# A change to a kernel

A Trainium2 kernel in raw Bass. Each change is traced through the code before it is run; then its result is given, and at the end why.

## The inputs

From the reference program:

~~~python
kernel_name = 'mk_xattn_seq_d2_seqx_r4_4c130d'
~~~

The reference program's inputs, by name, type and shape:

~~~text
x: float32 [4, 512, 512]
ctx_2048: float32 [4, 512, 512]
L0_xattn_ln1_w: float32 [512]
L0_xattn_ln1_b: float32 [512]
L0_xattn_ln2_w: float32 [512]
L0_xattn_ln2_b: float32 [512]
L0_xattn_maa_x: float32 [512]
L0_xattn_maa_w1: float32 [512, 160]
L0_xattn_maa_w2: float32 [5, 32, 512]
L0_xattn_maa_stack: float32 [5, 512]
L0_xattn_time_decay: float32 [512]
L0_xattn_decay_w1: float32 [512, 64]
L0_xattn_decay_w2: float32 [64, 512]
L0_xattn_faaaa: float32 [32, 16]
L0_xattn_Wr: float32 [512, 512]
L0_xattn_Wk: float32 [512, 512]
L0_xattn_Wv: float32 [512, 512]
L0_xattn_Wg: float32 [512, 512]
L0_xattn_Wo: float32 [512, 512]
L0_xattn_gn_w: float32 [512]
L0_xattn_gn_b: float32 [512]
L0_xattn_ffn_maa_k: float32 [512]
L0_xattn_ffn_maa_r: float32 [512]
L0_xattn_ffn_Wk: float32 [512, 512]
L0_xattn_ffn_Wr: float32 [512, 512]
L0_xattn_ffn_Wv: float32 [512, 512]
L1_xattn_ln1_w: float32 [512]
L1_xattn_ln1_b: float32 [512]
L1_xattn_ln2_w: float32 [512]
L1_xattn_ln2_b: float32 [512]
L1_xattn_maa_x: float32 [512]
L1_xattn_maa_w: float32 [512]
L1_xattn_maa_k: float32 [512]
L1_xattn_maa_v: float32 [512]
L1_xattn_maa_r: float32 [512]
L1_xattn_maa_g: float32 [512]
L1_xattn_maa_w1: float32 [512, 160]
L1_xattn_maa_w2: float32 [5, 32, 512]
L1_xattn_time_decay: float32 [512]
L1_xattn_decay_w1: float32 [512, 64]
L1_xattn_decay_w2: float32 [64, 512]
L1_xattn_faaaa: float32 [32, 16, 1]
L1_xattn_Wr: float32 [512, 512]
L1_xattn_Wk: float32 [512, 512]
L1_xattn_Wv: float32 [512, 512]
L1_xattn_Wg: float32 [512, 512]
L1_xattn_Wo: float32 [512, 512]
L1_xattn_gn_w: float32 [512]
L1_xattn_gn_b: float32 [512]
L1_xattn_fmaa_k: float32 [512]
L1_xattn_fmaa_r: float32 [512]
L1_xattn_fWk: float32 [512, 512]
L1_xattn_fWr: float32 [512, 512]
L1_xattn_fWv: float32 [512, 512]
~~~

## The kernel

This version passes the check below. Parts that the changes do not touch are left out, as marked.

~~~python
import numpy as np
import concourse.bass as bass
from concourse import mybir
from contextlib import ExitStack
F32 = mybir.dt.float32
ALU = mybir.AluOpType
ACT = mybir.ActivationFunctionType
P = 128
LAYERS, B, T, C = 2, 4, 512, 512
H, S = 32, 16
CT, TT = C // P, T // P
DM, DD, NF = 32, 64, 5
EPS = 1e-5
VG = 4
GROUPS = S // VG
SLOTS = 3
NGROUP = CT * GROUPS
BW, BK, BR, BV, BG = range(NF)
LN1W, LN1B, MAAX, MAAW, MAAK, MAAR, MAAV, MAAG, TDECAY, UBONUS = range(10)
NVA = 10
MAA = {BW: MAAW, BK: MAAK, BR: MAAR, BV: MAAV, BG: MAAG}
GNW, GNB, LN2W, LN2B, FMK, FMR = range(6)
NVF = 6
WK, WR, WV, WG = range(4)
WO, FK, FR, FV = range(4)
IDENT, HMEAN, CENTRE, HONES, REDUCE = 0, 1, 2, 3, 4
NCONST = REDUCE + S
WORK = 4
MIX_ORDER = [(f, c) for f in (BW, BV, BK, BR, BG) for c in range(CT)]
def mix_jobs(*branches):
    return [("mix", f, c) for f in branches for c in range(CT)]
JOBS = [("maa_hidden", 0), ("maa_hidden", 1)]
JOBS += mix_jobs(BW, BV) + [("decay_hidden",)] + mix_jobs(BK) + [("w", 0), ("v", 0)]
JOBS += mix_jobs(BR) + [("k", 0)] + mix_jobs(BG) + [("r", 0)]
for _c in range(1, CT):
    JOBS += [("w", _c), ("v", _c), ("k", _c), ("r", _c)] + [("g", _c - 2)] * (_c > 1)
# ... lines 37 to 43 left out
BANK = {job: i % WORK for i, job in enumerate(JOBS)}
TURN = {job: i // WORK for i, job in enumerate(JOBS)}
PER_BANK = [sum(BANK[j] == b for j in JOBS) for b in range(WORK)]
class Flag:
    def __init__(self, sem, per, primed=0):
        self.sem, self.per, self.primed = sem, per, primed
    def wait(self, engine, it, n):
        engine.wait_ge(self.sem, it * self.per + (n + self.primed))
def build(nc, x, weights_a, weights_f, maa_w1, maa_w2, decay_w1, decay_w2, vectors_a, vectors_f, prev, s0, consts, out):
    ctx = ExitStack()
    with ctx:
        def sb(name, shape):
            return ctx.enter_context(nc.sbuf_tensor(name, shape, F32))
        def flag(name, per=1, primed=0):
            return Flag(ctx.enter_context(nc.semaphore(name)), per, primed)
        wa = sb("wa", [P, 4, CT, C])
        wf = sb("wf", [P, 4, CT, C])
        mw1 = sb("mw1", [P, CT, NF * DM])
        mw2 = sb("mw2", [P, 2, C])
        dw1 = sb("dw1", [P, CT, DD])
        dw2 = sb("dw2", [DD, C])
        va = sb("va", [P, NVA, CT])
        vf = sb("vf", [P, NVF, CT])
        bonus = sb("bonus", [P, CT, P])
        cst = sb("cst", [P, NCONST, P])
# ... lines 69 to 72 left out
        sx = sb("sx", [P, CT, T])
        mixed = sb("mixed", [P, 4, CT, T])
        hid = sb("hid", [P, T])
        hid4 = sb("hid4", [DM, T])
        dhid = sb("dhid", [DD, T])
        kt = sb("kt", [P, 2, T])
        rt = sb("rt", [P, 2, T])
        vt = sb("vt", [P, 2, T])
        wt = sb("wt", [P, 2, T])
        ring = sb("ring", [P, SLOTS, VG, T])
        states = sb("states", [P, VG, T])
        rk = sb("rk", [P, T])
        uv = sb("uv", [P, T])
        sq = sb("sq", [P, T])
# ... lines 87 to 96 left out
        xxx = mixed[:, 0]
        SLOT = {BK: 0, BR: 1, BV: 2, BW: 3, BG: 3}
# ... lines 99 to 103 left out
        work = [ctx.enter_context(nc.psum_tensor(f"work{i}", [P, 512], F32)) for i in range(WORK)]
        py = [ctx.enter_context(nc.psum_tensor(f"py{i}", [P, 512], F32)) for i in range(2)]
        pbonus = ctx.enter_context(nc.psum_tensor("pbonus", [P, 512], F32))
        pvar = ctx.enter_context(nc.psum_tensor("pvar", [P, 512], F32))
        first = [py[0], py[1], pbonus, pvar]
        full = [flag(f"work_full{b}", PER_BANK[b]) for b in range(WORK)]
        consts_in = flag("consts_in")
        gates_passed = flag("gates_passed")
        power_ready = flag("power_ready")
        vectors_a_in = flag("vectors_a_in")
        weights_a_in = flag("weights_a_in")
        weights_f_in = flag("weights_f_in")
        batch_done = flag("batch_done", TT, primed=1)
# ... lines 117 to 127 left out
        xa_ready = flag("xa_ready", CT)
        sx_ready = flag("sx_ready", 2 * CT)
        xxx_ready = flag("xxx_ready", CT)
        hid_ready = flag("hid_ready", 2)
        dhid_ready = flag("dhid_ready")
        mterm_done = flag("mterm_done", NF * CT)
        mix_ready = flag("mix_ready", NF * CT)
        exp_done = flag("exp_done", CT)
# ... lines 136 to 141 left out
        uv_ready = flag("uv_ready", CT)
# ... lines 143 to 145 left out
        scan_done = flag("scan_done", NGROUP * VG)
        rs_ready = flag("rs_ready", NGROUP * 3)
        reduced = flag("reduced", NGROUP)
        sq_ready = flag("sq_ready", CT)
        var_ready = flag("var_ready", CT)
        yln_done = flag("yln_done", CT)
        ystd_done = flag("ystd_done", CT)
# ... lines 153 to 167 left out
        LEFT = {}
# ... lines 169 to 178 left out
            LEFT["wo", t] = xatt_ready, t + 1
            LEFT["fr", t] = rr_ready, t + 1
            LEFT["fv", t] = gated_done, t + 1
        for i in range(2):
            LEFT["maa_hidden", i] = hid_ready, i + 1
        for i, (f, c) in enumerate(MIX_ORDER):
            LEFT["mix", f, c] = mterm_done, i + 1
        LEFT["decay_hidden",] = dhid_ready, 1
        out_t = out.rearrange("b (i p) c -> b p i c", p=P)
        x_t = x.rearrange("b (i p) c -> b p i c", p=P)
        DMAS_A, DMAS_F = 4 + 4, 1 + 4
        def bank(job):
            return work[BANK[job]]
        def pass_gate(engine):
            engine.sem_inc(gates_passed.sem, 1)
        def take(engine, it, job):
            full[BANK[job]].wait(engine, it, TURN[job] + 1)
        def spread(c, v):
            rows = vt[:, c % 2]
            step = rows.ap[0][0]
            return bass.AP(rows.tensor, rows.offset + v * step, [[S * step, P // S], [0, S], [1, T]])
        block = ctx.enter_context(nc.Block())
        @block.sync
        def _(sp):
            for tile, src in ((cst, consts), (pv, prev), (st0, s0)):
                sp.dma_start(tile[:], src).then_inc(consts_in.sem, 16)
            sp.dma_start(va[:], vectors_a[0]).then_inc(vectors_a_in.sem, 16)
            with sp.Fori(0, LAYERS) as layer:
                gate_ready.wait(sp, layer * B, 0)
                pass_gate(sp)
                for tile, src in ((mw1, maa_w1), (mw2, maa_w2), (dw1, decay_w1), (dw2, decay_w2)):
                    sp.dma_start(tile[:], src[bass.ds(layer, 1)][0]).then_inc(weights_a_in.sem, 16)
                for i in (WV, WK, WR, WG):
                    sp.dma_start(wa[:, i], weights_a[bass.ds(layer, 1)][0, :, i]).then_inc(weights_a_in.sem, 16)
                batch_done.wait(sp, layer * B, 0)
                pass_gate(sp)
                sp.dma_start(vf[:], vectors_f[bass.ds(layer, 1)][0]).then_inc(weights_f_in.sem, 16)
                for i in range(4):
                    sp.dma_start(wf[:, i], weights_f[bass.ds(layer, 1)][0, :, i]).then_inc(weights_f_in.sem, 16)
                with sp.Fori(0, B) as b:
                    it = layer * B + b
                    for j in range(NGROUP):
                        c, q = j // GROUPS, j % GROUPS
                        if q == 0:
                            v_ready.wait(sp, it, c + 1)
                            pass_gate(sp)
                        if j >= SLOTS:
                            reduced.wait(sp, it, j - SLOTS + 1)
                        for i in range(VG):
                            sp.dma_start(ring[:, j % SLOTS, i], spread(c, VG * q + i)).then_inc(vb_in[j % SLOTS].sem, 16)
                gate_ready.wait(sp, layer * B + B, 0)
                pass_gate(sp)
                sp.dma_start(va[:], vectors_a[bass.ds((layer + 1) % LAYERS, 1)][0]).then_inc(vectors_a_in.sem, 16)
            sp.wait_ge(vectors_a_in.sem, 16 * (LAYERS + 1))
        @block.scalar
        def _(act):
# ... lines 235 to 237 left out
            act.wait_ge(power_ready.sem, 2)
            def leave(it, job, dst, func, done, **kw):
                take(act, it, job)
                nc.scalar.activation(dst, bank(job)[0:dst.shape[0], :], func, **kw).then_inc(done.sem, 1)
            def leave_w(it, c):
                leave(it, ("w", c), wt[:, c % 2], ACT.Exp, exp_done, bias=va[:, TDECAY, c:c + 1])
                exp_done.wait(act, it, c + 1)
                nc.scalar.activation(wt[:, c % 2], wt[:, c % 2], ACT.Exp, scale=-1.0).then_inc(w_ready.sem, 1)
            def leave_tile(it, name, c, dst, done):
                leave(it, (name, c), dst[:, c % 2], ACT.Identity, done)
            def square(it, c):
                reduced.wait(act, it, GROUPS * (c + 1))
                if c > 0:
                    var_ready.wait(act, it, c)
                nc.scalar.activation(sq[:], py[c % 2][:], ACT.Square).then_inc(sq_ready.sem, 1)
            def deviation(it, c):
                var_ready.wait(act, it, c + 1)
                if c > 0:
                    yz_done.wait(act, it, c)
                nc.scalar.activation(yn[:], pvar[:], ACT.Ln, bias=eps[:, 0:1]).then_inc(yln_done.sem, 1)
                yln_done.wait(act, it, c + 1)
                nc.scalar.activation(yn[:], yn[:], ACT.Exp, scale=-0.5).then_inc(ystd_done.sem, 1)
            def affine(it, c):
                yn_ready.wait(act, it, c + 1)
                nc.scalar.activation(yn[:], yn[:], ACT.Identity, scale=vf[:, GNW, c:c + 1],
                                     bias=vf[:, GNB, c:c + 1]).then_inc(affine_done.sem, 1)
            def xa_tiles(it, row, banks, full_of, ready, vectors, weight, bias):
                full_of(0)
                nc.scalar.copy(xa[:, :, 0], row).then_inc(prev_ready.sem, 1)
                for c in range(CT):
                    full_of(c)
                    nc.scalar.activation(xa[:, c, 1:], banks[c][:], ACT.Identity, scale=vectors[:, weight, c:c + 1],
                                         bias=vectors[:, bias, c:c + 1]).then_inc(ready.sem, 1)
            act.wait_ge(vectors_a_in.sem, 16)
            xa_tiles(0, pv[:, 0, 1], first, lambda c: act.wait_ge(first_turned.sem, c + 1), xa_ready, va, LN1W, LN1B)
            for b in range(B):
                act.dma_start(out[b], x[b]).then_inc(home.sem, 16)
            with act.Fori(0, LAYERS) as layer:
                with act.Fori(0, B) as b:
                    it = layer * B + b
                    nc.scalar.copy(srow[:], st0[:, bass.ds(b, 1)][:, 0]).then_inc(s0_ready.sem, 1)
                    leave(it, ("maa_hidden", 0), hid[:], ACT.Tanh, hid_ready)
                    leave(it, ("maa_hidden", 1), hid4[:], ACT.Tanh, hid_ready)
                    leave(it, ("decay_hidden",), dhid[:], ACT.Tanh, dhid_ready)
                    home.wait(act, it, 16 * B)
                    act.dma_start(xres[:], out_t[bass.ds(b, 1)][0]).then_inc(xres_in.sem, 16)
                    leave_w(it, 0)
                    leave_tile(it, "v", 0, vt, v_ready)
                    leave_tile(it, "k", 0, kt, k_ready)
                    leave_tile(it, "r", 0, rt, r_ready)
                    act.wait_ge(weights_f_in.sem, layer * (16 * DMAS_F) + 16 * DMAS_F)
                    for c in range(CT):
                        if c > 0:
                            square(it, c - 1)
                        if c < CT - 1:
                            if c > 0:
                                rs_ready.wait(act, it, 3 * GROUPS * c)
                            leave_w(it, c + 1)
                            leave_tile(it, "v", c + 1, vt, v_ready)
                        else:
                            leave(it, ("g", c - 1), gate[:, c - 1], ACT.Identity, gate_ready)
                        if c > 0:
# ... lines 300 to 309 left out
                            leave_tile(it, "r", c + 1, rt, r_ready)
                            if c > 0:
                                leave(it, ("g", c - 1), gate[:, c - 1], ACT.Identity, gate_ready)
                    square(it, CT - 1)
                    act.dma_start(xn, out_t[bass.ds((b + 1) % B, 1)][0]).then_inc(xn_in.sem, 16)
                    deviation(it, CT - 1)
                    affine(it, CT - 1)
# ... lines 317 to 328 left out
                    batch_done.wait(act, it, TT)
                    act.dma_start(out_t[bass.ds(b, 1)][0], xres[:]).then_inc(home.sem, 16)
            act.wait_ge(home.sem, 16 * (B + LAYERS * B))
            act.wait_ge(xn_in.sem, 16 * (1 + LAYERS * B))
        @block.gpsimd
        def _(pool):
            nc.gpsimd.memset(power[:], -0.5).then_inc(power_ready.sem, 1)
            nc.gpsimd.memset(eps[:], EPS).then_inc(power_ready.sem, 1)
            pool.wait_ge(power_ready.sem, 2)
            with pool.Fori(0, 2 * LAYERS * B + 1) as i:
                pool.wait_ge(vareps_ready.sem, i + 1)
                nc.gpsimd.tensor_tensor(rstd[:], vareps[:], power[:], ALU.pow).then_inc(rstd_done.sem, 1)
        @block.vector
        def _(dve):
            nc.vector.nop().then_inc(batch_done.sem, 1)
            nc.vector.nop().then_inc(gated_done.sem, TT)
            dve.wait_ge(consts_in.sem, 3 * 16)
            def normalise(it, half, src, dst):
                n = half * TT
                for t in range(TT):
                    if half:
                        xatt_ready.wait(dve, it, t + 1)
                    nc.vector.bn_stats(stats[:, t], src[:, t]).then_inc(stats_done.sem, 1)
                stats_done.wait(dve, it, n + TT)
                pass_gate(dve)
                for t in range(TT):
                    nc.vector.bn_aggr(mv[:, t], stats[:, t]).then_inc(moments_done.sem, 1)
                moments_done.wait(dve, it, n + TT)
                nc.vector.tensor_scalar(vareps[:], mv[:, :, 1], EPS, None, ALU.add).then_inc(vareps_ready.sem, 1)
                rstd_done.wait(dve, it, half + 1)
                for t in range(TT):
                    nc.vector.tensor_scalar(dst[:, t], src[:, t], mv[:, t, 0:1], rstd[:, t:t + 1],
                                            ALU.subtract, ALU.mult).then_inc(normed_ready.sem, 1)
            def shift(it, half, c):
                nc.vector.tensor_tensor(sx[:, c], xa[:, c, 0:T], xa[:, c, 1:], ALU.subtract).then_inc(sx_ready.sem, 1)
            def blend(dst, c, weight, done):
                nc.vector.scalar_tensor_tensor(dst[:, c], sx[:, c], weight, xa[:, c, 1:], ALU.mult, ALU.add).then_inc(done.sem, 1)
            def shift_and_blend(it, half, dst, vectors, weight, done):
                for c in range(CT + 1):
                    if c < CT:
                        (xc_ready if half else xa_ready).wait(dve, it, c + 1)
                        shift(it, half, c)
                    if c > 0:
                        sx_ready.wait(dve, it, half * CT + c)
                        blend(dst, c - 1, vectors[:, weight, c - 1:c], done)
            def mix_add(it, i):
                f, c = MIX_ORDER[i]
                mterm_done.wait(dve, it, i + 1)
                nc.vector.tensor_tensor(mixed[:, SLOT[f], c], scratch[i % 2][:], xa[:, c, 1:],
                                        ALU.add).then_inc(mix_ready.sem, 1)
            def ynorm(it, c):
                ystd_done.wait(dve, it, c + 1)
                nc.vector.tensor_tensor(yn[:], py[c % 2][:], yn[:], ALU.mult).then_inc(yn_ready.sem, 1)
            def ygate(it, c):
                affine_done.wait(dve, it, c + 1)
                gate_ready.wait(dve, it, c + 1)
                nc.vector.tensor_tensor(yg[:, c, 1:], yn[:], gate[:, c], ALU.mult).then_inc(yz_done.sem, 1)
            def ysilu(it, lo, hi):
                if lo == 0:
                    sig_ready.wait(dve, it, 1)
                yz_done.wait(dve, it, hi)
                nc.vector.tensor_tensor(yg[:, lo:hi, 1:], yg[:, lo:hi, 1:], sig[:, lo:hi], ALU.mult).then_inc(yg_ready.sem, 1)
            def group(it, j):
                c, q = j // GROUPS, j % GROUPS
                s, h = j % SLOTS, c % 2
                vb_in[s].wait(dve, it, (j // SLOTS + 1) * VG * 16)
                for i in range(2):
                    part = ring[:, s, 2 * i:2 * i + 2]
                    nc.vector.tensor_tensor(part, part, kt[:, h:h + 1].broadcast_to([P, 2, T]),
                                            ALU.mult).then_inc(kv_done.sem, 1)
                if q == 0:
                    w_ready.wait(dve, it, c + 1)
                if j > 0:
                    rs_ready.wait(dve, it, 3 * j)
                for i in range(VG):
                    kv_done.wait(dve, it, 2 * j + i // 2 + 1)
                    nc.vector.tensor_tensor_scan(states[:, i], wt[:, h], ring[:, s, i],
                                                 srow[:, c, VG * q + i:VG * q + i + 1],
                                                 ALU.mult, ALU.add).then_inc(scan_done.sem, 1)
                for i in range(2):
                    scan_done.wait(dve, it, VG * j + 2 * i + 2)
                    nc.vector.tensor_tensor(ring[:, s, 2 * i:2 * i + 2, 1:], states[:, 2 * i:2 * i + 2, 0:T - 1],
                                            rt[:, h:h + 1, 1:].broadcast_to([P, 2, T - 1]),
                                            ALU.mult).then_inc(rs_ready.sem, 1)
                nc.vector.tensor_scalar(ring[:, s, :, 0], srow[:, c, VG * q:VG * q + VG], rt[:, h, 0:1], None,
                                        ALU.mult).then_inc(rs_ready.sem, 1)
            def first_half(it):
                xn_in.wait(dve, it, 16)
                normalise(it, 0, xn, xn)
            def second_half(it):
                prev_ready.wait(dve, it, 1)
                shift_and_blend(it, 0, xxx, va, MAAX, xxx_ready)
            first_half(0)
            second_half(0)
            with dve.Fori(0, LAYERS) as layer:
# ... lines 424 to 426 left out
                with dve.Fori(0, B) as b:
                    it = layer * B + b
                    for i, (f, c) in enumerate(MIX_ORDER):
                        take(dve, it, ("mix", f, c))
                        if i >= 2:
                            mix_ready.wait(dve, it, i - 1)
                        if (f, c) == (BG, 0):
                            take(dve, it, ("decay_hidden",))
                        nc.vector.scalar_tensor_tensor(scratch[i % 2][:], bank(("mix", f, c))[:], va[:, MAA[f], c:c + 1],
                                                       sx[:, c], ALU.add, ALU.mult).then_inc(mterm_done.sem, 1)
                        if i > 0:
# ... lines 438 to 440 left out
                    for c in range(CT):
# ... lines 442 to 444 left out
                        if c == 0:
                            mix_ready.wait(dve, it, NF * CT)
                        nc.vector.tensor_tensor(rk[:], rt[:, c % 2], kt[:, c % 2], ALU.mult).then_inc(rk_ready.sem, 1)
                        group(it, GROUPS * c)
                        bonus_sum.wait(dve, it, c + 1)
                        if c > 0:
                            reduced.wait(dve, it, GROUPS * c)
                        nc.vector.tensor_tensor(uv[:], pbonus[:], vt[:, c % 2], ALU.mult).then_inc(uv_ready.sem, 1)
                        group(it, GROUPS * c + 1)
                        group(it, GROUPS * c + 2)
# ... lines 455 to 479 left out
                    for t in range(TT):
                        take(dve, it, ("fv", t))
                        rr_ready.wait(dve, it, t + 1)
                        if t >= 2:
                            batch_done.wait(dve, it, t - 1)
                        nc.vector.tensor_tensor(scratch[t % 2][:], bank(("fv", t))[:], rr[:, t], ALU.mult).then_inc(gated_done.sem, 1)
                        gated_done.wait(dve, it, t + 1)
                        nc.vector.tensor_tensor(xres[:, t], xres[:, t], scratch[t % 2][:], ALU.add).then_inc(batch_done.sem, 1)
        @block.tensor
        def _(pe):
            pe.wait_ge(consts_in.sem, 3 * 16)
            def enter(it, job):
                if TURN[job] > 0:
                    done, n = LEFT[JOBS[JOBS.index(job) - WORK]]
                    done.wait(pe, it, n)
                else:
                    name, t = [j for j in JOBS if BANK[j] == BANK[job]][-1]
                    assert name == "fv"
                    gated_done.wait(pe, it, t + 1 - TT)
            def filled(ins, job):
                ins.then_inc(full[BANK[job]].sem, 1)
            def project(it, job, weight, src, column, width=P, ready=None):
                enter(it, job)
                for i in range(CT):
                    if ready:
                        ready.wait(pe, it, i + 1)
                    ins = nc.tensor.matmul(bank(job)[0:width, :], weight[:, i, column:column + width], src[:, i],
                                           start=i == 0, stop=i == CT - 1)
                filled(ins, job)
            def project_tokens(it, job, weight, src, t, tiles=range(CT)):
                if tiles[0] == 0:
                    enter(it, job)
                for i in tiles:
                    ins = nc.tensor.matmul(bank(job)[:], src[:, i, P * t:P * (t + 1)], weight[:, i],
                                           start=i == 0, stop=i == CT - 1)
                if tiles[-1] == CT - 1:
                    filled(ins, job)
            def transposes(src, banks, before, after):
                for t in range(TT):
                    for c in range(CT):
                        before(t, c)
                        ins = nc.tensor.transpose(banks[c][:, P * t:P * (t + 1)], src[:, t, P * c:P * (c + 1)], cst[:, IDENT])
                        if t == TT - 1:
                            ins.then_inc(after(c), 1)
            def transpose_jobs(it, name, ready, src):
                def before(t, c):
                    if c == 0:
                        ready(t)
                    if t == 0:
                        enter(it, (name, c))
                transposes(src, [bank((name, c)) for c in range(CT)], before, lambda c: full[BANK[name, c]].sem)
            def mixes(it, f):
                for c in range(CT):
                    job = ("mix", f, c)
                    enter(it, job)
                    lo = DM * f if f < 4 else 0
                    src = hid if f < 4 else hid4
                    filled(nc.tensor.matmul(bank(job)[:], mw2[lo:lo + DM, f // 4, P * c:P * (c + 1)], src[lo:lo + DM, :],
                                            start=True, stop=True), job)
            def project_w(it, c):
                dhid_ready.wait(pe, it, 1)
                enter(it, ("w", c))
                filled(nc.tensor.matmul(bank(("w", c))[:], dw2[:, P * c:P * (c + 1)], dhid[:], start=True, stop=True), ("w", c))
            def project_tile(it, name, which, f, c):
                mix_ready.wait(pe, it, (MIX_ORDER.index((f, CT - 1)) + 1))
                project(it, (name, c), wa[:, which], mixed[:, SLOT[f]], P * c)
            def reduce(it, j):
                c, q = j // GROUPS, j % GROUPS
                if q == 0 and c >= 2:
                    yn_ready.wait(pe, it, c - 1)
                rs_ready.wait(pe, it, 3 * (j + 1))
                for i in range(VG):
                    ins = nc.tensor.matmul(py[c % 2][:], cst[:, REDUCE + VG * q + i], ring[:, j % SLOTS, i],
                                           start=q == 0 and i == 0, stop=q == GROUPS - 1 and i == VG - 1)
                ins.then_inc(reduced.sem, 1)
            def variance(it, c):
                sq_ready.wait(pe, it, c + 1)
                if c > 0:
                    yln_done.wait(pe, it, c)
                nc.tensor.matmul(pvar[:], cst[:, HMEAN], sq[:], start=True, stop=True).then_inc(var_ready.sem, 1)
            def recurrence_bonus(it, c):
                rk_ready.wait(pe, it, c + 1)
                if c > 0:
                    uv_ready.wait(pe, it, c)
                nc.tensor.matmul(pbonus[:], bonus[:, c], rk[:], start=True, stop=True).then_inc(bonus_sum.sem, 1)
            transposes(xn, first, lambda t, c: normed_ready.wait(pe, 0, t + 1) if c == 0 else None, lambda c: first_turned.sem)
            with pe.Fori(0, LAYERS) as layer:
                pe.wait_ge(weights_a_in.sem, layer * (16 * DMAS_A) + 16 * DMAS_A)
                pe.wait_ge(bonus_ready.sem, layer * CT + CT)
                pass_gate(pe)
                with pe.Fori(0, B) as b:
                    it = layer * B + b
                    xxx_ready.wait(pe, it, 1)
                    project(it, ("maa_hidden", 0), mw1, xxx, 0, ready=xxx_ready)
                    project(it, ("maa_hidden", 1), mw1, xxx, P, DM)
                    hid_ready.wait(pe, it, 2)
                    mixes(it, BW)
                    mixes(it, BV)
                    mix_ready.wait(pe, it, CT)
                    project(it, ("decay_hidden",), dw1, mixed[:, SLOT[BW]], 0, DD)
                    mixes(it, BK)
                    project_w(it, 0)
                    project_tile(it, "v", WV, BV, 0)
# ... lines 583 to 586 left out
                    for c in range(CT):
                        more = c < CT - 1
                        recurrence_bonus(it, c)
                        reduce(it, GROUPS * c)
                        if c > 0:
                            variance(it, c - 1)
                        if more:
                            project_w(it, c + 1)
                            project_tile(it, "v", WV, BV, c + 1)
                        else:
                            project_tile(it, "g", WG, BG, c - 1)
                        reduce(it, GROUPS * c + 1)
                        uv_ready.wait(pe, it, c + 1)
                        nc.tensor.matmul(py[c % 2][:], cst[:, CENTRE], uv[:], start=False, stop=False)
                        if more:
                            project_tile(it, "k", WK, BK, c + 1)
                        else:
                            project_tile(it, "g", WG, BG, c)
                        reduce(it, GROUPS * c + 2)
                        if more:
                            project_tile(it, "r", WR, BR, c + 1)
                            if c > 0:
                                project_tile(it, "g", WG, BG, c - 1)
                        reduce(it, GROUPS * c + 3)
                    pe.wait_ge(weights_f_in.sem, layer * (16 * DMAS_F) + 16 * DMAS_F)
                    for tiles, n in ((range(CT - 2), 1), (range(CT - 2, CT - 1), 2), (range(CT - 1, CT), 3)):
                        yg_ready.wait(pe, it, n)
                        for t in range(TT):
                            project_tokens(it, ("wo", t), wf[:, WO], yg[:, :, 1:], t, tiles)
                            if n == 1 and t == 0:
                                variance(it, CT - 1)
                    transpose_jobs(it, "xc", lambda t: normed_ready.wait(pe, it, TT + t + 1), normed)
                    for c in range(CT):
                        project(it, ("fk", c), wf[:, FK], xk2, P * c, ready=xk2_ready if c == 0 else None)
                    xr2_ready.wait(pe, it, CT)
                    for t in range(TT):
                        project_tokens(it, ("fr", t), wf[:, FR], xr2, t)
                    transpose_jobs(it, "xa", lambda t: normed_ready.wait(pe, it + 1, t + 1), xn)
                    kk_ready.wait(pe, it, CT)
                    for t in range(TT):
                        project_tokens(it, ("fv", t), wf[:, FV], kk, t)
def program(nc):
    shapes = {
        "x": [B, T, C], "weights_a": [LAYERS, P, 4, CT, C], "weights_f": [LAYERS, P, 4, CT, C],
        "maa_w1": [LAYERS, P, CT, NF * DM], "maa_w2": [LAYERS, P, 2, C], "decay_w1": [LAYERS, P, CT, DD],
        "decay_w2": [LAYERS, DD, C], "vectors_a": [LAYERS, P, NVA, CT], "vectors_f": [LAYERS, P, NVF, CT],
        "prev": [P, B, 2, CT], "s0": [P, B, CT, S], "consts": [P, NCONST, P],
    }
    args = {n: nc.dram_tensor(f"in_{n}", s, F32, kind="ExternalInput").ap() for n, s in shapes.items()}
    out = nc.dram_tensor("out", [B, T, C], F32, kind="ExternalOutput").ap()
    build(nc, *args.values(), out)
def constants():
    row = np.arange(P)
    same = (row[:, None] // S == row[None, :] // S).astype(np.float32)
    m = np.zeros((P, NCONST, P), np.float32)
    m[:, IDENT] = np.eye(P)
    m[:, HMEAN] = same / S
    m[:, CENTRE] = np.eye(P) - same / S
    m[:, HONES] = same
    for v in range(S):
        m[:, REDUCE + v] = same * ((row % S == v)[None, :] - 1.0 / S)
    return m
def kernel(**inputs):
    import concourse.bacc as bacc
    from concourse.bass_utils import run_bass_kernel_spmd
    a = {k: np.asarray(v) for k, v in inputs.items()}
    def both(names0, names1, lay):
        return np.ascontiguousarray(np.stack([lay([a["L0_xattn_" + n] if isinstance(n, str) else n for n in names0]),
                                              lay([a["L1_xattn_" + n] if isinstance(n, str) else n for n in names1])]))
    def rows(w):
        return w.reshape(CT, P, -1).transpose(1, 0, 2)
    def transposed(ws):
        return np.stack([rows(w.T) for w in ws], axis=1)
    def columns(vs):
        return np.stack([v.reshape(CT, P).T for v in vs], axis=1)
    order0, order1 = [1, 0, 3, 2, 4], [0, 1, 3, 2, 4]
    stack = a["L0_xattn_maa_stack"]
    def maa_in(names, order):
        w = a[names].reshape(C, NF, DM)[:, order].reshape(C, NF * DM)
        return rows(w)
    def maa_out(names, order):
        w = a[names][order]
        return np.stack([w[:4].reshape(4 * DM, C), np.concatenate([w[4]] * 4)], axis=1)
    ctx = a["ctx_2048"]
    feeds = {
        "x": a["x"],
        "weights_a": both(["Wk", "Wr", "Wv", "Wg"], ["Wk", "Wr", "Wv", "Wg"], transposed),
        "weights_f": both(["Wo", "ffn_Wk", "ffn_Wr", "ffn_Wv"], ["Wo", "fWk", "fWr", "fWv"], transposed),
        "maa_w1": np.stack([maa_in("L0_xattn_maa_w1", order0), maa_in("L1_xattn_maa_w1", order1)]),
        "maa_w2": np.stack([maa_out("L0_xattn_maa_w2", order0), maa_out("L1_xattn_maa_w2", order1)]),
        "decay_w1": both(["decay_w1"], ["decay_w1"], lambda w: rows(w[0])),
        "decay_w2": both(["decay_w2"], ["decay_w2"], lambda w: w[0]),
        "vectors_a": both(["ln1_w", "ln1_b", "maa_x", stack[1], stack[0], stack[3], stack[2], stack[4], "time_decay", "faaaa"],
                          ["ln1_w", "ln1_b", "maa_x", "maa_w", "maa_k", "maa_r", "maa_v", "maa_g", "time_decay", "faaaa"], columns),
        "vectors_f": both(["gn_w", "gn_b", "ln2_w", "ln2_b", "ffn_maa_k", "ffn_maa_r"],
                          ["gn_w", "gn_b", "ln2_w", "ln2_b", "fmaa_k", "fmaa_r"], columns),
        "prev": ctx[:, :2].reshape(B, 2, CT, P).transpose(3, 0, 1, 2),
        "s0": ctx[:, 2:2 + S].reshape(B, CT, P, S).transpose(2, 0, 1, 3),
        "consts": constants(),
    }
    feeds = {f"in_{n}": np.ascontiguousarray(v) for n, v in feeds.items()}
    nc = bacc.Bacc("TRN2", target_bir_lowering=False, num_devices=1)
    program(nc)
    result = run_bass_kernel_spmd(nc, [feeds], core_ids=[0])
    return result.results[0]["out"]
~~~

## The check

Each version is built for the chip and then run in the instruction-level simulator with its race detector on. The run must end, and the outputs must be finite and agree with the reference within bounds. A version can fail by a data race, a semaphore race, a deadlock, NaN or inf, wrong values, a read of memory that it has not written, or a refusal by the build. The simulator fills memory that was never written with NaN and refuses most reads of bytes that still belong to an earlier tile.

## Change 1, to the kernel above

~~~diff
--- before.py
+++ after.py
@@ -12,6 +12,7 @@
 DM, DD, NF = 32, 64, 5
 EPS = 1e-5
 VG = 4
+Q = P // VG
 GROUPS = S // VG
 SLOTS = 3
 NGROUP = CT * GROUPS
@@ -23,14 +24,14 @@
 NVF = 6
 WK, WR, WV, WG = range(4)
 WO, FK, FR, FV = range(4)
-IDENT, HMEAN, CENTRE, HONES, REDUCE = 0, 1, 2, 3, 4
-NCONST = REDUCE + S
+IDENT, HMEAN, CENTRE, HONES, REDUCE = range(5)
+NCONST = 5
 WORK = 4
 MIX_ORDER = [(f, c) for f in (BW, BV, BK, BR, BG) for c in range(CT)]
 def mix_jobs(*branches):
     return [("mix", f, c) for f in branches for c in range(CT)]
-JOBS = [("maa_hidden", 0), ("maa_hidden", 1)]
-JOBS += mix_jobs(BW, BV) + [("decay_hidden",)] + mix_jobs(BK) + [("w", 0), ("v", 0)]
+JOBS = [("maa_hidden",)]
+JOBS += mix_jobs(BW, BV) + [("hidden2",)] + mix_jobs(BK) + [("w", 0), ("v", 0)]
 JOBS += mix_jobs(BR) + [("k", 0)] + mix_jobs(BG) + [("r", 0)]
 for _c in range(1, CT):
     JOBS += [("w", _c), ("v", _c), ("k", _c), ("r", _c)] + [("g", _c - 2)] * (_c > 1)
@@ -59,9 +60,9 @@
         wa = sb("wa", [P, 4, CT, C])
         wf = sb("wf", [P, 4, CT, C])
         mw1 = sb("mw1", [P, CT, NF * DM])
-        mw2 = sb("mw2", [P, 2, C])
+        mw2 = sb("mw2", [P, NF, C])
         dw1 = sb("dw1", [P, CT, DD])
-        dw2 = sb("dw2", [DD, C])
+        dw2 = sb("dw2", [P, C])
         va = sb("va", [P, NVA, CT])
         vf = sb("vf", [P, NVF, CT])
         bonus = sb("bonus", [P, CT, P])
@@ -73,8 +74,7 @@
         sx = sb("sx", [P, CT, T])
         mixed = sb("mixed", [P, 4, CT, T])
         hid = sb("hid", [P, T])
-        hid4 = sb("hid4", [DM, T])
-        dhid = sb("dhid", [DD, T])
+        hid2 = sb("hid2", [P, T])
         kt = sb("kt", [P, 2, T])
         rt = sb("rt", [P, 2, T])
         vt = sb("vt", [P, 2, T])
@@ -110,6 +110,7 @@
         consts_in = flag("consts_in")
         gates_passed = flag("gates_passed")
         power_ready = flag("power_ready")
+        zeros_ready = flag("zeros_ready")
         vectors_a_in = flag("vectors_a_in")
         weights_a_in = flag("weights_a_in")
         weights_f_in = flag("weights_f_in")
@@ -128,8 +129,8 @@
         xa_ready = flag("xa_ready", CT)
         sx_ready = flag("sx_ready", 2 * CT)
         xxx_ready = flag("xxx_ready", CT)
-        hid_ready = flag("hid_ready", 2)
-        dhid_ready = flag("dhid_ready")
+        hid_ready = flag("hid_ready")
+        hid2_ready = flag("hid2_ready")
         mterm_done = flag("mterm_done", NF * CT)
         mix_ready = flag("mix_ready", NF * CT)
         exp_done = flag("exp_done", CT)
@@ -146,6 +147,8 @@
         scan_done = flag("scan_done", NGROUP * VG)
         rs_ready = flag("rs_ready", NGROUP * 3)
         reduced = flag("reduced", NGROUP)
+        raw_ready = flag("raw_ready", CT)
+        centred = flag("centred", CT)
         sq_ready = flag("sq_ready", CT)
         var_ready = flag("var_ready", CT)
         yln_done = flag("yln_done", CT)
@@ -179,11 +182,10 @@
             LEFT["wo", t] = xatt_ready, t + 1
             LEFT["fr", t] = rr_ready, t + 1
             LEFT["fv", t] = gated_done, t + 1
-        for i in range(2):
-            LEFT["maa_hidden", i] = hid_ready, i + 1
+        LEFT["maa_hidden",] = hid_ready, 1
         for i, (f, c) in enumerate(MIX_ORDER):
             LEFT["mix", f, c] = mterm_done, i + 1
-        LEFT["decay_hidden",] = dhid_ready, 1
+        LEFT["hidden2",] = hid2_ready, 1
         out_t = out.rearrange("b (i p) c -> b p i c", p=P)
         x_t = x.rearrange("b (i p) c -> b p i c", p=P)
         DMAS_A, DMAS_F = 4 + 4, 1 + 4
@@ -196,7 +198,7 @@
         def spread(c, v):
             rows = vt[:, c % 2]
             step = rows.ap[0][0]
-            return bass.AP(rows.tensor, rows.offset + v * step, [[S * step, P // S], [0, S], [1, T]])
+            return bass.AP(rows.tensor, rows.offset + (Q * (v % VG) + v // VG) * step, [[GROUPS * step, P // S], [0, S], [1, T]])
         block = ctx.enter_context(nc.Block())
         @block.sync
         def _(sp):
@@ -245,10 +247,13 @@
                 nc.scalar.activation(wt[:, c % 2], wt[:, c % 2], ACT.Exp, scale=-1.0).then_inc(w_ready.sem, 1)
             def leave_tile(it, name, c, dst, done):
                 leave(it, (name, c), dst[:, c % 2], ACT.Identity, done)
-            def square(it, c):
+            def raw(it, c):
                 reduced.wait(act, it, GROUPS * (c + 1))
                 if c > 0:
                     var_ready.wait(act, it, c)
+                nc.scalar.activation(sq[:], py[c % 2][:], ACT.Identity).then_inc(raw_ready.sem, 1)
+            def square(it, c):
+                centred.wait(act, it, c + 1)
                 nc.scalar.activation(sq[:], py[c % 2][:], ACT.Square).then_inc(sq_ready.sem, 1)
             def deviation(it, c):
                 var_ready.wait(act, it, c + 1)
@@ -276,9 +281,8 @@
                 with act.Fori(0, B) as b:
                     it = layer * B + b
                     nc.scalar.copy(srow[:], st0[:, bass.ds(b, 1)][:, 0]).then_inc(s0_ready.sem, 1)
-                    leave(it, ("maa_hidden", 0), hid[:], ACT.Tanh, hid_ready)
-                    leave(it, ("maa_hidden", 1), hid4[:], ACT.Tanh, hid_ready)
-                    leave(it, ("decay_hidden",), dhid[:], ACT.Tanh, dhid_ready)
+                    leave(it, ("maa_hidden",), hid[:], ACT.Tanh, hid_ready)
+                    leave(it, ("hidden2",), hid2[0:DD + DM], ACT.Tanh, hid2_ready)
                     home.wait(act, it, 16 * B)
                     act.dma_start(xres[:], out_t[bass.ds(b, 1)][0]).then_inc(xres_in.sem, 16)
                     leave_w(it, 0)
@@ -288,11 +292,14 @@
                     act.wait_ge(weights_f_in.sem, layer * (16 * DMAS_F) + 16 * DMAS_F)
                     for c in range(CT):
                         if c > 0:
-                            square(it, c - 1)
+                            raw(it, c - 1)
                         if c < CT - 1:
                             if c > 0:
                                 rs_ready.wait(act, it, 3 * GROUPS * c)
                             leave_w(it, c + 1)
+                        if c > 0:
+                            square(it, c - 1)
+                        if c < CT - 1:
                             leave_tile(it, "v", c + 1, vt, v_ready)
                         else:
                             leave(it, ("g", c - 1), gate[:, c - 1], ACT.Identity, gate_ready)
@@ -310,6 +317,7 @@
                             leave_tile(it, "r", c + 1, rt, r_ready)
                             if c > 0:
                                 leave(it, ("g", c - 1), gate[:, c - 1], ACT.Identity, gate_ready)
+                    raw(it, CT - 1)
                     square(it, CT - 1)
                     act.dma_start(xn, out_t[bass.ds((b + 1) % B, 1)][0]).then_inc(xn_in.sem, 16)
                     deviation(it, CT - 1)
@@ -342,6 +350,7 @@
         def _(dve):
             nc.vector.nop().then_inc(batch_done.sem, 1)
             nc.vector.nop().then_inc(gated_done.sem, TT)
+            nc.vector.memset(hid2[DD + DM:], 0.0).then_inc(zeros_ready.sem, 1)
             dve.wait_ge(consts_in.sem, 3 * 16)
             def normalise(it, half, src, dst):
                 n = half * TT
@@ -431,7 +440,7 @@
                         if i >= 2:
                             mix_ready.wait(dve, it, i - 1)
                         if (f, c) == (BG, 0):
-                            take(dve, it, ("decay_hidden",))
+                            take(dve, it, ("hidden2",))
                         nc.vector.scalar_tensor_tensor(scratch[i % 2][:], bank(("mix", f, c))[:], va[:, MAA[f], c:c + 1],
                                                        sx[:, c], ALU.add, ALU.mult).then_inc(mterm_done.sem, 1)
                         if i > 0:
@@ -448,7 +457,7 @@
                         group(it, GROUPS * c)
                         bonus_sum.wait(dve, it, c + 1)
                         if c > 0:
-                            reduced.wait(dve, it, GROUPS * c)
+                            centred.wait(dve, it, c)
                         nc.vector.tensor_tensor(uv[:], pbonus[:], vt[:, c % 2], ALU.mult).then_inc(uv_ready.sem, 1)
                         group(it, GROUPS * c + 1)
                         group(it, GROUPS * c + 2)
@@ -488,6 +497,7 @@
         @block.tensor
         def _(pe):
             pe.wait_ge(consts_in.sem, 3 * 16)
+            pe.wait_ge(zeros_ready.sem, 1)
             def enter(it, job):
                 if TURN[job] > 0:
                     done, n = LEFT[JOBS[JOBS.index(job) - WORK]]
@@ -529,17 +539,24 @@
                         enter(it, (name, c))
                 transposes(src, [bank((name, c)) for c in range(CT)], before, lambda c: full[BANK[name, c]].sem)
             def mixes(it, f):
+                (hid_ready if f < 4 else hid2_ready).wait(pe, it, 1)
                 for c in range(CT):
                     job = ("mix", f, c)
                     enter(it, job)
-                    lo = DM * f if f < 4 else 0
-                    src = hid if f < 4 else hid4
-                    filled(nc.tensor.matmul(bank(job)[:], mw2[lo:lo + DM, f // 4, P * c:P * (c + 1)], src[lo:lo + DM, :],
+                    filled(nc.tensor.matmul(bank(job)[:], mw2[:, f, P * c:P * (c + 1)], (hid if f < 4 else hid2)[:],
                                             start=True, stop=True), job)
+            def hidden2(it):
+                job = ("hidden2",)
+                enter(it, job)
+                for i in range(CT):
+                    for j, (weight, column, src) in enumerate(((dw1, 0, mixed[:, SLOT[BW]]), (dw1, Q, mixed[:, SLOT[BW]]), (mw1, P, xxx))):
+                        ins = nc.tensor.matmul(bank(job)[Q * j:Q * (j + 1), :], weight[:, i, column:column + Q], src[:, i],
+                                               start=i == 0, stop=i == CT - 1)
+                filled(ins, job)
             def project_w(it, c):
-                dhid_ready.wait(pe, it, 1)
+                hid2_ready.wait(pe, it, 1)
                 enter(it, ("w", c))
-                filled(nc.tensor.matmul(bank(("w", c))[:], dw2[:, P * c:P * (c + 1)], dhid[:], start=True, stop=True), ("w", c))
+                filled(nc.tensor.matmul(bank(("w", c))[:], dw2[:, P * c:P * (c + 1)], hid2[:], start=True, stop=True), ("w", c))
             def project_tile(it, name, which, f, c):
                 mix_ready.wait(pe, it, (MIX_ORDER.index((f, CT - 1)) + 1))
                 project(it, (name, c), wa[:, which], mixed[:, SLOT[f]], P * c)
@@ -549,9 +566,14 @@
                     yn_ready.wait(pe, it, c - 1)
                 rs_ready.wait(pe, it, 3 * (j + 1))
                 for i in range(VG):
-                    ins = nc.tensor.matmul(py[c % 2][:], cst[:, REDUCE + VG * q + i], ring[:, j % SLOTS, i],
-                                           start=q == 0 and i == 0, stop=q == GROUPS - 1 and i == VG - 1)
+                    ins = nc.tensor.matmul(py[c % 2][Q * i:Q * (i + 1), :], cst[:, REDUCE, Q * q:Q * (q + 1)], ring[:, j % SLOTS, i],
+                                           start=q == 0, stop=q == GROUPS - 1)
                 ins.then_inc(reduced.sem, 1)
+            def centre(it, c):
+                raw_ready.wait(pe, it, c + 1)
+                uv_ready.wait(pe, it, c + 1)
+                nc.tensor.matmul(py[c % 2][:], cst[:, CENTRE], uv[:], start=True, stop=False)
+                nc.tensor.matmul(py[c % 2][:], cst[:, CENTRE], sq[:], start=False, stop=True).then_inc(centred.sem, 1)
             def variance(it, c):
                 sq_ready.wait(pe, it, c + 1)
                 if c > 0:
@@ -570,13 +592,11 @@
                 with pe.Fori(0, B) as b:
                     it = layer * B + b
                     xxx_ready.wait(pe, it, 1)
-                    project(it, ("maa_hidden", 0), mw1, xxx, 0, ready=xxx_ready)
-                    project(it, ("maa_hidden", 1), mw1, xxx, P, DM)
-                    hid_ready.wait(pe, it, 2)
+                    project(it, ("maa_hidden",), mw1, xxx, 0, ready=xxx_ready)
                     mixes(it, BW)
                     mixes(it, BV)
                     mix_ready.wait(pe, it, CT)
-                    project(it, ("decay_hidden",), dw1, mixed[:, SLOT[BW]], 0, DD)
+                    hidden2(it)
                     mixes(it, BK)
                     project_w(it, 0)
                     project_tile(it, "v", WV, BV, 0)
@@ -587,26 +607,27 @@
                     for c in range(CT):
                         more = c < CT - 1
                         recurrence_bonus(it, c)
-                        reduce(it, GROUPS * c)
-                        if c > 0:
-                            variance(it, c - 1)
                         if more:
                             project_w(it, c + 1)
+                        if c > 0:
+                            centre(it, c - 1)
+                        if more:
                             project_tile(it, "v", WV, BV, c + 1)
                         else:
                             project_tile(it, "g", WG, BG, c - 1)
-                        reduce(it, GROUPS * c + 1)
-                        uv_ready.wait(pe, it, c + 1)
-                        nc.tensor.matmul(py[c % 2][:], cst[:, CENTRE], uv[:], start=False, stop=False)
+                        reduce(it, GROUPS * c)
+                        if c > 0:
+                            variance(it, c - 1)
                         if more:
                             project_tile(it, "k", WK, BK, c + 1)
                         else:
                             project_tile(it, "g", WG, BG, c)
-                        reduce(it, GROUPS * c + 2)
+                        reduce(it, GROUPS * c + 1)
                         if more:
                             project_tile(it, "r", WR, BR, c + 1)
-                            if c > 0:
-                                project_tile(it, "g", WG, BG, c - 1)
+                        reduce(it, GROUPS * c + 2)
+                        if more and c > 0:
+                            project_tile(it, "g", WG, BG, c - 1)
                         reduce(it, GROUPS * c + 3)
                     pe.wait_ge(weights_f_in.sem, layer * (16 * DMAS_F) + 16 * DMAS_F)
                     for tiles, n in ((range(CT - 2), 1), (range(CT - 2, CT - 1), 2), (range(CT - 1, CT), 3)):
@@ -614,6 +635,8 @@
                         for t in range(TT):
                             project_tokens(it, ("wo", t), wf[:, WO], yg[:, :, 1:], t, tiles)
                             if n == 1 and t == 0:
+                                centre(it, CT - 1)
+                            if n == 1 and t == 2:
                                 variance(it, CT - 1)
                     transpose_jobs(it, "xc", lambda t: normed_ready.wait(pe, it, TT + t + 1), normed)
                     for c in range(CT):
@@ -628,23 +651,28 @@
 def program(nc):
     shapes = {
         "x": [B, T, C], "weights_a": [LAYERS, P, 4, CT, C], "weights_f": [LAYERS, P, 4, CT, C],
-        "maa_w1": [LAYERS, P, CT, NF * DM], "maa_w2": [LAYERS, P, 2, C], "decay_w1": [LAYERS, P, CT, DD],
-        "decay_w2": [LAYERS, DD, C], "vectors_a": [LAYERS, P, NVA, CT], "vectors_f": [LAYERS, P, NVF, CT],
+        "maa_w1": [LAYERS, P, CT, NF * DM], "maa_w2": [LAYERS, P, NF, C], "decay_w1": [LAYERS, P, CT, DD],
+        "decay_w2": [LAYERS, P, C], "vectors_a": [LAYERS, P, NVA, CT], "vectors_f": [LAYERS, P, NVF, CT],
         "prev": [P, B, 2, CT], "s0": [P, B, CT, S], "consts": [P, NCONST, P],
     }
     args = {n: nc.dram_tensor(f"in_{n}", s, F32, kind="ExternalInput").ap() for n, s in shapes.items()}
     out = nc.dram_tensor("out", [B, T, C], F32, kind="ExternalOutput").ap()
     build(nc, *args.values(), out)
+def value_order():
+    row = np.arange(P)
+    return S * (row % Q // GROUPS) + VG * (row % GROUPS) + row // Q
 def constants():
-    row = np.arange(P)
-    same = (row[:, None] // S == row[None, :] // S).astype(np.float32)
+    key_head = np.arange(P) // S
+    head = value_order() // S
+    same = (head[:, None] == head[None, :]).astype(np.float32)
     m = np.zeros((P, NCONST, P), np.float32)
     m[:, IDENT] = np.eye(P)
     m[:, HMEAN] = same / S
     m[:, CENTRE] = np.eye(P) - same / S
-    m[:, HONES] = same
-    for v in range(S):
-        m[:, REDUCE + v] = same * ((row % S == v)[None, :] - 1.0 / S)
+    m[:, HONES] = key_head[:, None] == head[None, :]
+    column = np.arange(Q)
+    for q in range(GROUPS):
+        m[:, REDUCE, Q * q:Q * (q + 1)] = (key_head[:, None] == column[None, :] // GROUPS) & (column % GROUPS == q)[None, :]
     return m
 def kernel(**inputs):
     import concourse.bacc as bacc
@@ -655,31 +683,44 @@
                                               lay([a["L1_xattn_" + n] if isinstance(n, str) else n for n in names1])]))
     def rows(w):
         return w.reshape(CT, P, -1).transpose(1, 0, 2)
+    order = (P * np.arange(CT)[:, None] + value_order()[None, :]).reshape(-1)
     def transposed(ws):
         return np.stack([rows(w.T) for w in ws], axis=1)
+    def attention(ws):
+        return transposed([ws[0], ws[1], ws[2][order], ws[3][order]])
+    def feed_forward(ws):
+        return transposed([ws[0][:, order]] + ws[1:])
+    def after(vs):
+        return columns([vs[0][order], vs[1][order]] + vs[2:])
     def columns(vs):
         return np.stack([v.reshape(CT, P).T for v in vs], axis=1)
     order0, order1 = [1, 0, 3, 2, 4], [0, 1, 3, 2, 4]
     stack = a["L0_xattn_maa_stack"]
-    def maa_in(names, order):
-        w = a[names].reshape(C, NF, DM)[:, order].reshape(C, NF * DM)
+    def maa_in(names, branches):
+        w = a[names].reshape(C, NF, DM)[:, branches].reshape(C, NF * DM)
         return rows(w)
-    def maa_out(names, order):
-        w = a[names][order]
-        return np.stack([w[:4].reshape(4 * DM, C), np.concatenate([w[4]] * 4)], axis=1)
+    def maa_out(names, branches):
+        w = a[names][branches]
+        laid = np.zeros((P, NF, C), w.dtype)
+        for f in range(NF):
+            lo = DM * f if f < NF - 1 else DD
+            laid[lo:lo + DM, f] = w[f]
+        return laid
+    def decay_out(ws):
+        return np.concatenate([ws[0], np.zeros((P - DD, C), ws[0].dtype)])
     ctx = a["ctx_2048"]
     feeds = {
         "x": a["x"],
-        "weights_a": both(["Wk", "Wr", "Wv", "Wg"], ["Wk", "Wr", "Wv", "Wg"], transposed),
-        "weights_f": both(["Wo", "ffn_Wk", "ffn_Wr", "ffn_Wv"], ["Wo", "fWk", "fWr", "fWv"], transposed),
+        "weights_a": both(["Wk", "Wr", "Wv", "Wg"], ["Wk", "Wr", "Wv", "Wg"], attention),
+        "weights_f": both(["Wo", "ffn_Wk", "ffn_Wr", "ffn_Wv"], ["Wo", "fWk", "fWr", "fWv"], feed_forward),
         "maa_w1": np.stack([maa_in("L0_xattn_maa_w1", order0), maa_in("L1_xattn_maa_w1", order1)]),
         "maa_w2": np.stack([maa_out("L0_xattn_maa_w2", order0), maa_out("L1_xattn_maa_w2", order1)]),
         "decay_w1": both(["decay_w1"], ["decay_w1"], lambda w: rows(w[0])),
-        "decay_w2": both(["decay_w2"], ["decay_w2"], lambda w: w[0]),
+        "decay_w2": both(["decay_w2"], ["decay_w2"], decay_out),
         "vectors_a": both(["ln1_w", "ln1_b", "maa_x", stack[1], stack[0], stack[3], stack[2], stack[4], "time_decay", "faaaa"],
                           ["ln1_w", "ln1_b", "maa_x", "maa_w", "maa_k", "maa_r", "maa_v", "maa_g", "time_decay", "faaaa"], columns),
         "vectors_f": both(["gn_w", "gn_b", "ln2_w", "ln2_b", "ffn_maa_k", "ffn_maa_r"],
-                          ["gn_w", "gn_b", "ln2_w", "ln2_b", "fmaa_k", "fmaa_r"], columns),
+                          ["gn_w", "gn_b", "ln2_w", "ln2_b", "fmaa_k", "fmaa_r"], after),
         "prev": ctx[:, :2].reshape(B, 2, CT, P).transpose(3, 0, 1, 2),
         "s0": ctx[:, 2:2 + S].reshape(B, CT, P, S).transpose(2, 0, 1, 3),
         "consts": constants(),
~~~

### Trace

1. The hunks, in order.
- Q = 32; `NCONST` drops from 20 to 5.
- JOBS: one `maa_hidden`; `decay_hidden` becomes `hidden2`; every later bank index moves by one.
- `mw2` becomes [P, 5, C], `dw2` [P, C]; `hid4` and `dhid` give way to `hid2` [P, T].
- New flags `zeros_ready`, `hid2_ready`, `raw_ready`, `centred`; `hid_ready` goes to one per trip; LEFT is edited.
- `spread` takes a new offset and partition step.
- ACT: `raw` copies py to sq, `square` waits on `centred` and moves after `leave_w`.
- DVE: memset of `hid2[96:]`; uv waits on `centred`.
- PE: full-height `mixes`, `hidden2`, quadrant `reduce`, `centre`, a new order in the c loop and the wo loop.
- Host: value order for v, g, gn, Wo columns; new constants; padded `mw2` and `dw2`.

2. Space. `cst` loses 15*512 = 7680 bytes per partition, `mw2` gains 3*2048 = 6144, and two [.., T] tensors become one, saving 2048. Use falls.

3. Jobs and banks. Indices: maa_hidden 0, BW 1-4, BV 5-8, hidden2 9, BK 10-13, w0 14, v0 15, BR 16-19, k0 20, BG 21-24, r0 25, w1 26. PE issues in the same order: `hidden2(it)` comes after `mixes(it, BV)`. BW,3 (job 4) enters on `hid_ready` 1; hidden2 enters on job 5's `mterm_done` 5; BK,3 (job 13) enters on `hid2_ready`, which ACT posts in its second `leave`. In the c loop PE issues w, v, k, r, then g(c-1), as JOBS lists them. r3 waits for g0, left by ACT at c=1; g1 waits for w3, left at the top of ACT's c=2. The tail of JOBS is left out, and the assertion on `fv` needs only that its last four jobs are fv.

4. hid2. Who writes every row that PE reads? `project_w` and BG use all 128 rows. ACT writes `hid2[0:DD + DM]`, rows 0-95, from bank rows 0-95; DVE's memset writes 96-127, and `pe.wait_ge(zeros_ready.sem, 1)` precedes all. Weight rows: `laid[64:96, 4]` for BG, zeros elsewhere; `dw2` rows 64-127 are zeros. Zeros multiply finite tanh values. The overwrite next trip follows PE's next hidden2, which follows this trip's last read of hid2 on PE. Both directions are ordered.

5. hidden2's matmuls. Three groups interleave over i in one bank with `start=i == 0`. Outputs are rows 0-31, 32-63, 64-95. The Trainium skill's PSUM page says `first_mm` clears bits for the bank times the quadrants written and that groups in different quadrants are independent. Columns: dw1 0:32, dw1 32:64, mw1 128:160 of 160. Legal, and no bits are lost.

6. hidden2 now reads `xxx` late, and `xxx = mixed[:, 0]` is also SLOT[BK]. Can DVE overwrite it first? The first BK write is `mix_add` of i=8, which waits `mterm_done` 9; that follows `take` of (BK, 0), a matmul issued after hidden2. The TensorE page states that matmuls start and complete in program order, so the fill proves the reads over. The BG write to slot 3 follows likewise, besides `take(dve, it, ("hidden2",))`.

7. Row permutation. Row r holds head (r%32)//4 and value 4*(r%4) + r//32, so (h, v) sits at 32*(v%4) + 4*h + v//4. `spread` starts at 32*(v%4) + v//4, steps 4 rows over 8 heads, 16 copies each; for v=15 the rows are 99 to 127. Only dim 0 steps partitions, besides a zero step, on the source. The destination stays in key order, matching kt, wt and srow column 4q+i.

8. reduce. For group q and i, lhsT is `cst[:, REDUCE, 32q:32q+32]`, nonzero where key head = column//4 and column%4 = q. Output row 32i + 4h + q is the row of v = 4q+i. Trips: q=0 starts each of four quadrants; q=1..3 add, writing zero sums to the other rows. The starts of i=1..3 leave quadrant 0's bits alone. Output starts 0/32/64/96 are the positions the TensorE page names.

9. Bonus and normalisation. HONES maps key head to value-order head; its use for `bonus` is in left-out lines, but the tensor's column axis is the matmul's output row, so pbonus matches vt's order. HMEAN and CENTRE use `head` on both axes. gn and Wg rows, and Wo's input columns, use `order`; the LN2 and FFN vectors do not. `after` calls `columns`, defined before any call. Old py was centred y plus centred uv; new py is CENTRE@uv + CENTRE@sq with sq = raw y. Equal.

10. py and sq, c=0 and 1. raw(0) waits `reduced` 4, copies py[0] into sq. `centre` waits `raw_ready` 1 and `uv_ready` 1, then starts py[0] afresh and adds. square(0) waits `centred` 1 before overwriting sq and reading py[0]. variance(0) waits `sq_ready` 1. raw(1) waits `var_ready` 1, so sq is free. reduce for c=2 into py[0] waits `yn_ready` 1, after ynorm(0) has read it. Is there a bank conflict while centre(0) writes? ACT finished by `raw_ready`, and DVE touches py only after `ystd_done`. Closed.

11. uv. DVE's write for c waits `centred` c, which follows centre(c-1), its last reader. For c=0 of the next trip, ynorm(3) waited on a chain from variance(3), which follows centre(3).

12. Does the new order lock? At c=1, ACT does raw(0), needing `reduced` 4 from the end of PE's c=0; then leave_w(2), whose matmul PE issues before centre(0); then square(0), needing centre(0); then v2, which PE issues after. PE's centre(0) needs only raw(0) and uv(0), both earlier. DVE's uv(1) waits centre(0), which needs nothing of DVE's c=1 beyond the earlier rk. At c=3, centre(2) needs raw(2), which needs `reduced` 12 and `var_ready` 2 from PE's c=2; no cycle. At the tail, raw(3) needs `reduced` 16 and `var_ready` 3, both earlier on PE; centre(3) comes after wo 0, and variance(3) after wo 2, whose bank needs g2, left by ACT before raw(3). `yg_ready` 1 concerns tiles 0 and 1, not tile 3. The remaining DVE placement of ynorm is left out; variance keeps its place after reduce(4c).

13. Moved `square` and vt: `rs_ready` 12c still precedes leave_w and v(c+1), so the readers of c-1 are done. Weight reloads at a layer's edge wait on all gates; the last reads of mw2, dw2 and wa precede g3 on PE.

14. Forecast. The riskiest new access is the late read of `xxx` in slot 0, closed by `take` of (BK, 0) after the in-order hidden2 matmuls; next is the reuse of py and sq, closed by `raw_ready` and `centred`. No fault was found; left-out DVE lines leave a small doubt.

Verdict before the run: it passes the check (chance of passing: 86 in 100).

### Result

The version passed the check.

## Why change 1 passed

A near version failed with a data race:

~~~text
RaceCondition: Serialization hazard (Pool instruction with Q7 core 6 writing SBUF partitions 96-111 then Pool instruction with Q7 core 0 writing SBUF partitions 96-111): the earlier instruction is Pool instruction #6 and engine Pool is only synchronized with Pool instructions through #4 when the current instruction issues; two Q7 cores both reading, or both writing, the same 16 SBUF partitions at the same time can corrupt data and hang the Pool engine (seen on trn2 hardware). Make the Pool engine wait for the earlier instruction's completion before it issues the current one.
Earlier instruction:
[cut]
~~~

From that version to this one:

~~~diff
--- before.py
+++ after.py
@@ -343,5 +343,4 @@
             nc.gpsimd.memset(power[:], -0.5).then_inc(power_ready.sem, 1)
             nc.gpsimd.memset(eps[:], EPS).then_inc(power_ready.sem, 1)
-            nc.gpsimd.memset(hid2[DD + DM:], 0.0).then_inc(zeros_ready.sem, 1)
             pool.wait_ge(power_ready.sem, 2)
             with pool.Fori(0, 2 * LAYERS * B + 1) as i:
@@ -352,4 +351,5 @@
             nc.vector.nop().then_inc(batch_done.sem, 1)
             nc.vector.nop().then_inc(gated_done.sem, TT)
+            nc.vector.memset(hid2[DD + DM:], 0.0).then_inc(zeros_ready.sem, 1)
             dve.wait_ge(consts_in.sem, 3 * 16)
             def normalise(it, half, src, dst):
~~~

The version holds because the zero fill of rows 96-127 of `hid2` is issued on the Vector engine: `nc.vector.memset(hid2[DD + DM:], 0.0).then_inc(zeros_ready.sem, 1)`. PE waits for it with `pe.wait_ge(zeros_ready.sem, 1)`, and ACT writes only `hid2[0:DD + DM]`, so the bytes have one writer and an ordered reader.

In the near version the same memset stood on Pool, after two memsets counted by `power_ready`. The wait `pool.wait_ge(power_ready.sem, 2)` stands after it, so nothing holds the `hid2` memset until those two have completed. The message names a Pool instruction whose core 6 writes partitions 96-111, then one whose core 0 writes the same partitions, with Pool synchronized only through #4 when #6 is the earlier. Cores are counted from the operand's start partition, so a write starting at 96 puts core 0 there, while one starting at 0 puts core 6 there. The instructions are cut from the message, but the `hid2` memset is the only Pool write in the printed block that starts at 96, so it is the later one; the earlier, writing from partition 0, is the memset of `power` or of `eps` before it.

The deciding rule, two Q7 cores both writing the same 16 partitions unordered, comes from the message. The GPSIMD page agrees that consecutive Pool instructions are no barrier between cores. The Vector engine has no Q7 cores.

Other places: `raw_ready`, `uv_ready` and `centred` order the reuse of `sq`, `py` and `uv`.

The trace in hindsight. Step 4 decided the point that mattered, that `zeros_ready` orders the fill before PE's reads, but it named the engine as "DVE's memset" without asking what that choice avoids; the Pool hazard was never considered. Steps 5, 8 and 10 close the quadrant groups and the centring on printed lines, and step 12 the new issue order as far as the printed lines go. Step 13 is inexact in one clause: the last read of `wa` is the g3 matmul itself, not one before it, and `gate_ready` still follows that read. Steps 3, 9 and 12 touched left-out lines: the tail of JOBS, the use of HONES, the placement of `ynorm`; step 14's doubt on the left-out Vector lines is settled for the simulator by the pass. No run on a chip is shown.

To carry over. When a Pool instruction follows another on overlapping partitions and their operands start at different partitions, check for a wait on the earlier one's completion between them, since the cores count from each operand's start even when the tensors differ.
